# A change to a kernel

A Trainium2 kernel in raw Bass. Each change is traced through the code before it is run; then its result is given, and at the end why.

## The inputs

The reference program's inputs, by name, type and shape:

~~~text
L0_attn_hidden: float32 [8, 1024, 128]
L0_attn_w_norm_in: float32 [128]
L0_attn_w_in_proj: float32 [128, 1544]
L0_attn_conv_w: float32 [256, 1, 4]
L0_attn_conv_b: float32 [256]
L0_attn_w_dt: float32 [8, 256]
L0_attn_b_dt: float32 [256]
L0_attn_A_log: float32 [8]
L0_attn_D: float32 [8]
L0_attn_w_norm_out: float32 [256]
L0_attn_w_out_proj: float32 [256, 128]
L0_ffn_Wg: float32 [128, 8]
L0_ffn_W1: float32 [8, 128, 256]
L0_ffn_b1: float32 [8, 256]
L0_ffn_W2: float32 [8, 256, 128]
L0_ffn_b2: float32 [8, 128]
~~~

## The kernel

This version passes the check below. Parts that the changes do not touch are left out, as marked.

~~~python
from contextlib import ExitStack
import numpy as np
import concourse.bass as bass
from concourse import mybir
ALU = mybir.AluOpType
ACT = mybir.ActivationFunctionType
F32 = mybir.dt.float32
F32R = mybir.dt.float32r
BF16 = mybir.dt.bfloat16
AX = mybir.AxisListType.X
P = 128
BATCH, SEQ, D = 8, 1024, 128
TOK = BATCH * SEQ
TILES = TOK // P
TG = 4
GT = TG * P
GROUPS = TOK // GT
GB = SEQ // GT
DI, NH, HD, NS, KC = 256, 8, 32, 64, 4
NP = NH // 2
HH = NH // 2
SLOTS = 4
NB = DI // P
O_X, O_B, O_C, O_DT = DI, 2 * DI, 2 * DI + NH * NS, 2 * DI + 2 * NH * NS
PROJ = O_DT + NH
WCOLS = O_DT + DI
# ... lines 27 to 30 left out
NE, FH = 8, 256
# ... lines 32 to 35 left out
        self.sem, self.per = nc.alloc_semaphore(name), per
    def of(self, idx, k=None):
        return idx * self.per + (self.per if k is None else k)
def due(idx):
    return not isinstance(idx, int) or idx >= 0
def apart(eng, idx):
    if not isinstance(idx, int):
# ... lines 43 to 45 left out
def build(nc, hidden, w_norm_in, w_in, conv_w, conv_b, w_dt, b_dt, a_log, d_skip, w_norm_out, w_out,
          wg, w1, b1, w2, b2, out):
    xall = nc.alloc_sbuf_tensor("xall", [P, TILES, D], F32)
    banks = [nc.alloc_psum_tensor(f"bank{i}", [P, 512], F32) for i in range(8)]
    with ExitStack() as front_buffers:
        att = attention(nc, front_buffers, xall, banks, hidden, w_norm_in, w_in, conv_w, conv_b, w_dt, b_dt, a_log,
                        d_skip, w_norm_out, w_out)
    with ExitStack() as expert_buffers:
        moe = experts(nc, expert_buffers, xall, banks, att, wg, w1, b1, w2, b2, out)
# ... lines 55 to 75 left out
def static(a, n):
    return slice(a, a + n)
def dynamic(a, n):
    return bass.ds(a, n)
def col(i, w=P):
    return slice(i * w, (i + 1) * w)
def attention(nc, buffers, xall, banks, hidden, w_norm_in, w_in, conv_w, conv_b, w_dt, b_dt, a_log,
              d_skip, w_norm_out, w_out):
    def keep(name, shape, dt=F32):
        return nc.alloc_sbuf_tensor(name, shape, dt)
    def sb(name, shape, dt=F32):
        return buffers.enter_context(nc.sbuf_tensor(name, shape, dt))
    def sig(name, per=1):
        return Signal(nc, name, per)
    PE, DVE, SE, PL = nc.tensor, nc.vector, nc.scalar, nc.gpsimd
    ident = keep("ident", [P, P])
    ones = keep("ones", [P, P])
    zeros = keep("zeros", [P, 1])
    neghalf = keep("neghalf", [P, TG])
    rank = keep("rank", [P, TG, NE])
    sel_a = keep("sel_a", [P, NH], BF16)
    rows1 = keep("rows1", [P, NH, GT], BF16)
    sel_e = keep("sel_e", [P, NB, P], BF16)
    dcol = keep("dcol", [P, NB])
    wo = keep("wo", [P, NB, D])
    s1 = keep("ln1_scale", [P, TILES])
    nb1 = keep("ln1_shift", [P, TILES])
    parts = keep("parts", [P, 2, GT], BF16)
    edec = keep("edec", [P, 2, NB, P])
    tdec = keep("tdec", [P, 2, NP])
    m_flat = keep("m", [P, 2 * NH * P])
    mg_flat = keep("mg", [P, 2 * NH * P])
    m = m_flat[:].rearrange("p (b h l) -> p b h l", b=2, h=NH)
    mg = mg_flat[:].rearrange("p (b h l) -> p b h l", b=2, h=NH)
# ... lines 110 to 117 stand in the diff
    ysq = keep("ysq", [P, 2, NB, P])
    ysum = keep("ysum", [P, 2, P])
    og = keep("og", [P, 2, TG, D + 2])
    pt = keep("pt", [P, 4, TG])
# ... lines 122 to 132 stand in the diff
    st6 = sb("st6", [P, TG, 6])
    mv = sb("mv", [P, TG, 2])
    lnt = sb("lnt", [P, 6, TG])
    thi = sb("thi", [P, GT], F32R)
    tlo = sb("tlo", [P, GT], F32R)
    dtv = sb("dtv", [P, NB, GT])
    dta = sb("dta", [P, NB, GT])
    cs = sb("cs", [NH, GT])
    mid = sb("mid", [NH, GT], BF16)
    xraw = sb("xraw", [P, 2, NB, KC - 1 + GT])
    xsig = sb("xsig", [P, NB, GT])
    zsig = sb("zsig", [P, NB, GT])
    wraw, wf = m_flat[:, 0:PROJ], mg_flat[:, 0:WCOLS]
    wdt_rows, wdt_in_t = m_flat[0:NH, PROJ:PROJ + DI], m_flat[0:NH, PROJ + DI:PROJ + DI + P]
    wo_raw = mg_flat[:, WCOLS:WCOLS + NB * D].rearrange("p (n d) -> p n d", n=NB)
    hsum = sb("hsum", [P, NB, NH])
# ... lines 149 to 154 left out
    alog = sb("alog", [NH, 1])
    ascale = sb("ascale", [NH, 1])
# ... lines 157 to 162 left out
    const_step = sig("pool_constants_built", 1)
# ... lines 164 to 166 left out
    cleared = sig("buffers_cleared", 1)
    ln_stats = sig("ln_stats_ready", 2 * TG)
    coef_step = sig("ln1_coefficient_steps", 10)
    h_ready = sig("h_ready", TG)
    fr_done = sig("front_products_done", 16)
    thi_ready = sig("thi_ready")
    tlo_ready = sig("tlo_ready")
    dtv_ready = sig("dtv_ready", NB)
    dta_ready = sig("softplus_tail_ready", 4)
    dtr_ready = sig("softplus_ready")
    scan_ready = sig("log_decay_scanned", TG)
    rows_ready = [nc.alloc_semaphore(f"log_decay_rows_ready{u}") for u in range(2)]
    part_ready = sig("log_decay_parts_ready", 5)
    xraw_ready = sig("xraw_ready", NB)
    hist_ready = sig("conv_history_ready")
    conv_step = sig("conv_steps", NB * KC + 1)
# ... lines 183 to 190 stand in the diff
    zt_ready = sig("zt_ready")
# ... lines 192 to 198 stand in the diff
    ss_done = sig("state_products_done")
    e_ready = sig("decay_rows_ready", 3)
    m_ready = sig("decays_ready", 2)
    btok_ready = sig("btok_ready")
    xtok_ready = sig("xtok_ready")
    ysq_ready = sig("ysq_ready")
    ysum_ready = sig("y_squares_summed")
    og_ready = sig("og_ready")
    mm_ready = sig("decays_masked", 2)
    xw_ready = sig("xw_ready", 2)
    dec_ready = sig("state_decayed")
    y4_ready = sig("y_gated")
    mg_ready = sig("scores_decayed", 2)
    state_ready = sig("state_ready", 2)
    y_step = sig("y_steps", 4)
    post_pool1 = sig("post_rms", 2)
    xn_ready = sig("xn_ready", TG)
    post_dve1 = sig("post_stats", 3 * TG)
    post_pool2 = sig("post_ln2", 2)
    centred = sig("post_centred", TG)
    x2_ready = sig("x2_ready", TG)
    def fr_uses(f, g):
# ... lines 221 to 227 stand in the diff
                seq.append((("xtr", n // SLOTS), xtok_ready, g * TG + n // SLOTS, 1))
            seq.append(((key,), s, f, k) if f is not None else None)
        return seq
    FRONT = [["h", "dt0", "dt1", "x0"], ["x1", "b0", "b1", "b2"], ["b3", "a", "z0", "z1"], ["c0", "c1", "c2", "c3"]]
    BLOCK = {"dt0": O_DT, "dt1": O_DT + P, "x0": O_X, "x1": O_X + P, "z0": 0, "z1": P}
    BLOCK.update({f"b{j}": O_B + j * P for j in range(NP)})
    BLOCK.update({f"c{j}": O_C + j * P for j in range(NP)})
    FR_INDEX = {k: n for n, k in enumerate(sum(FRONT, []))}
    class Front:
        def __init__(self, g, f, before):
            self.seq, self.before = fr_uses(f, g), before
            self.at = {u[0]: n for n, u in enumerate(self.seq) if u}
        def bank(self, *key):
            return banks[self.at[key] % 2]
        def free(self, eng, *key):
            both = self.before + self.seq
# ... lines 244 to 249 left out
    def load_all(sp):
# ... lines 251 to 265 left out
        for n in range(NB):
            for q in range(P // HD):
                hh = n * (P // HD) + q
                sp.dma_start(dcol[q * HD:(q + 1) * HD, n:n + 1],
                             d_skip[hh:hh + 1].rearrange("(h o) -> h o", o=1).to_broadcast([HD, 1]), **small
# ... lines 271 to 273 left out
    V_LOADS = (6 + NH) * 16
    CONST_IDENT = 3
    def pool_identity(pl):
        PL.memset(neghalf[:], -0.5).then_inc(const_step.sem, 1)
        PL.memset(ident[:], 0.0).then_inc(const_step.sem, 1)
        pl.wait_ge(const_step.sem, 2)
        PL.affine_select(out=ident[:], in_=ident[:], compare_op=ALU.not_equal, fill=1.0, base=0,
                         pattern=[[-1, P]], channel_multiplier=1).then_inc(const_step.sem, 1)
        pl.wait_ge(const_step.sem, CONST_IDENT)
    def pool_selectors(pl):
        PL.memset(sel_a[:], 0.0).then_inc(const_step.sem, 1)
        done = CONST_IDENT + 1
        for k in range(PARTS):
            pl.wait_ge(const_step.sem, done)
            PL.affine_select(out=sel_a[:], in_=sel_a[:], compare_op=ALU.not_equal, fill=1.0, base=-32 * k,
                             pattern=[[-1, NH]], channel_multiplier=1).then_inc(const_step.sem, 1)
            done += 1
        assert done == CONST_HEADS
        for buf in (hsum, sel_e, parts):
            PL.memset(buf[:], 0.0).then_inc(const_step.sem, 1)
            done += 1
        pl.wait_ge(const_step.sem, done)
        for n in range(NB):
            for q in range(P // HD):
                PL.memset(hsum[q * HD:(q + 1) * HD, n, n * 4 + q:n * 4 + q + 1], 1.0).then_inc(const_step.sem, 1)
                done += 1
        for k in range(PARTS):
            pl.wait_ge(const_step.sem, done)
            PL.affine_select(out=parts[:], in_=parts[:], compare_op=ALU.not_equal, fill=1.0, base=-32 * k - NH,
                             pattern=[[0, 2], [0, GT]], channel_multiplier=1).then_inc(const_step.sem, 1)
            for n in range(NB):
                v = sel_e[:, n, :].rearrange("p (q d) -> p q d", d=HD)
                PL.affine_select(out=v, in_=v, compare_op=ALU.not_equal, fill=1.0, base=-32 * k - 4 * n,
                                 pattern=[[-1, P // HD], [0, HD]], channel_multiplier=1).then_inc(const_step.sem, 1)
            done += 1 + NB
        assert done == CONSTS
# ... lines 310 to 316 stand in the diff
    def dve_row_constants(dve, u):
        dve.wait_ge(const_step.sem, CONST_HEADS)
# ... lines 319 to 325 stand in the diff
    def dve_prepare(dve):
        dve.wait_ge(w_loaded, W_LOADS)
        DVE.tensor_scalar(wf[:, 0:O_DT], wraw[:, 0:O_DT], wn_in[:, 0:1], None, ALU.mult).then_inc(prep.sem, 1)
        dve.wait_ge(prep_pe.sem, 1)
        DVE.tensor_copy(wdt_in_t, banks[7][0:NH, 0:P]).then_inc(prep.sem, 1)
        dve.wait_ge(prep_act.sem, 1)
        DVE.tensor_tensor(wlo[:, 0:O_DT], wf[:, 0:O_DT], whi[:, 0:O_DT].bitcast(F32), ALU.subtract
                          ).then_inc(prep.sem, 1)
        dve.wait_ge(prep_pe.sem, 2)
        DVE.tensor_scalar(wf[:, O_DT:WCOLS], banks[6][:, 0:DI], wn_in[:, 0:1], None, ALU.mult
                          ).then_inc(prep.sem, 1)
        dve.wait_ge(prep_act.sem, 2)
        DVE.tensor_tensor(wlo[:, O_DT:WCOLS], wf[:, O_DT:WCOLS], whi[:, O_DT:WCOLS].bitcast(F32), ALU.subtract
                          ).then_inc(prep.sem, 1)
    def dve_prepare_small(dve):
        dve.wait_ge(v_loaded, V_LOADS)
# ... lines 342 to 345 left out
        DVE.tensor_scalar(ascale[:], alog[:], -1.0 / HD, None, ALU.mult).then_inc(prep.sem, 1)
    def pe_prepare(pe):
        pe.wait_ge(const_step.sem, CONST_IDENT)
        pe.wait_ge(w_loaded, W_LOADS)
        PE.transpose(banks[7][0:NH, 0:P], wraw[:, O_DT:PROJ], ident[:]).then_inc(prep_pe.sem, 1)
        pe.wait_ge(prep.sem, 2)
        PE.matmul(banks[6][:, 0:DI], wdt_in_t, wdt_rows, start=True, stop=True).then_inc(prep_pe.sem, 1)
    def act_prepare(act):
        act.wait_ge(prep.sem, 1)
        SE.activation(whi[:, 0:O_DT], wf[:, 0:O_DT], ACT.Copy).then_inc(prep_act.sem, 1)
# ... lines 356 to 358 left out
        SE.activation(whi[:, O_DT:WCOLS], wf[:, O_DT:WCOLS], ACT.Copy).then_inc(prep_act.sem, 1)
        act.wait_ge(v_loaded, V_LOADS)
        SE.activation(alog[:], alog[:], ACT.Exp).then_inc(prep_act.sem, 1)
# ... lines 362 to 406 left out
    def act_h(act, f, par, dyn):
# ... lines 408 to 410 left out
        for i in range(TG):
            x = xall[:, dyn(f * TG + i, 1), :].rearrange("p o d -> p (o d)")
            SE.activation(h[:, par, i, :], x, ACT.Identity, scale=lnt[:, 0, i:i + 1], bias=lnt[:, 1, i:i + 1]
                          ).then_inc(h_ready.sem, 1)
    def pe_front(pe, f, par, fr, i, slot):
        key = FRONT[i][slot]
        bank = fr.bank(key)
        fr.free(pe, key)
        if key == "h":
            pe.wait_ge(h_ready.sem, h_ready.of(f))
            for i in range(TG):
                mm = PE.transpose(bank[:, col(i)], h[:, par, i, :], ident[:])
        elif key == "a":
            if isinstance(f, int) and f == 0:
                pe.wait_ge(const_step.sem, CONSTS)
            pe.wait_ge(dtr_ready.sem, dtr_ready.of(f))
            for n in range(NB):
                mm = PE.matmul(bank[0:NH, :], hsum[:, n, :], dtv[:, n, :], start=n == 0, stop=n == NB - 1)
        else:
            if key == "dt0":
                pe.wait_ge(thi_ready.sem, thi_ready.of(f))
                pe.wait_ge(tlo_ready.sem, tlo_ready.of(f))
                if isinstance(f, int) and f == 0:
                    pe.wait_ge(prep.sem, PREP_PROJ)
            w = slice(BLOCK[key], BLOCK[key] + P)
            PE.matmul(bank[:], whi[:, w], thi[:], start=True, stop=False)
            PE.matmul(bank[:], whi[:, w], tlo[:], start=False, stop=False)
            mm = PE.matmul(bank[:], wlo[:, w], thi[:], start=False, stop=True)
        mm.then_inc(fr_done.sem, 1)
    def fdone(f, key):
        return fr_done.of(f, FR_INDEX[key] + 1)
    def act_front(act, f, par, fr, i, slot):
        key = FRONT[i][slot]
        if key == "h":
# ... lines 445 to 447 left out
            SE.activation(thi[:], fr.bank("h")[:], ACT.Copy).then_inc(thi_ready.sem, 1)
        if key in ("dt0", "dt1"):
# ... lines 450 to 453 left out
            SE.activation(dta[:, n, :], fr.bank(key)[:], ACT.Abs, bias=bdt[:, n:n + 1]).then_inc(dta_ready.sem, 1)
        if key in ("x0", "x1"):
# ... lines 456 to 458 left out
                if due(f - 1):
                    act.wait_ge(hist_ready.sem, hist_ready.of(f - 1))
                if due(f - 2):
                    act.wait_ge(conv_step.sem, conv_step.of(f - 2))
            SE.activation(xraw[:, par, n, KC - 1:], fr.bank(key)[:], ACT.Copy).then_inc(xraw_ready.sem, 1)
            act.wait_ge(dta_ready.sem, dta_ready.of(f, 2 + n))
            if n == 0:
                SE.activation(dta[:], dta[:], ACT.Exp, scale=-1.0).then_inc(dta_ready.sem, 1)
            else:
                SE.activation(dta[:], dta[:], ACT.Ln, bias=1.0).then_inc(dta_ready.sem, 1)
        if key in ("b0", "b1", "b2", "b3"):
            j = int(key[1])
            act.wait_ge(fr_done.sem, fdone(f, key))
            if j == 0 and due(f - 2):
                act.wait_ge(btr_done.sem, btr_done.of((f - 2) * TG + TG - 1))
                act.wait_ge(gg_done.sem, gg_done.of((f - 2) * TG + TG - 1))
# ... lines 475 to 485 stand in the diff
            if n == 0 and due(f - 2):
                act.wait_ge(y4_ready.sem, y4_ready.of((f - 2) * TG + TG - 1))
            SE.activation(zt[par][:, n, :], fr.bank(key)[:], ACT.Copy).then_inc(z_ready.sem, 1)
    def act_x_sigmoid(act, f, par, step):
        if step == 0:
            act.wait_ge(conv_step.sem, conv_step.of(f))
            if due(f - 1):
                act.wait_ge(xt_ready.sem, xt_ready.of(f - 1))
            SE.activation(xsig[:], xt[par][:], ACT.Exp, scale=-1.0).then_inc(xsig_step.sem, 1)
        if step == 1:
            act.wait_ge(xsig_step.sem, xsig_step.of(f, 1))
            SE.activation(xsig[:], xsig[:], ACT.Ln, bias=1.0).then_inc(xsig_step.sem, 1)
        if step == 2:
            act.wait_ge(xsig_step.sem, xsig_step.of(f, 2))
            SE.activation(xsig[:], xsig[:], ACT.Exp, scale=-1.0).then_inc(xsig_step.sem, 1)
    def act_z_sigmoid(act, f, par, step):
        if step == 0:
            act.wait_ge(z_ready.sem, z_ready.of(f))
            if due(f - 1):
                act.wait_ge(zt_ready.sem, zt_ready.of(f - 1))
            SE.activation(zsig[:], zt[par][:], ACT.Exp, scale=-1.0).then_inc(zsig_step.sem, 1)
        if step == 1:
            act.wait_ge(zheld.sem, zheld.of(f))
            SE.activation(zsig[:], zsig[:], ACT.Ln, bias=1.0).then_inc(zsig_step.sem, 1)
# ... lines 510 to 520 stand in the diff
                dve.wait_ge(xraw_ready.sem, xraw_ready.of(f, n + 1))
                src = xraw[:, par, n, k:k + GT]
                if k == 0:
                    DVE.tensor_scalar(xt[par][:, n, :], src, cw[:, n, 0:1], cb[:, n:n + 1], ALU.mult, ALU.add
                                      ).then_inc(conv_step.sem, 1)
                else:
                    dve.wait_ge(conv_step.sem, conv_step.of(f, (k - 1) * NB + n + 1))
                    DVE.scalar_tensor_tensor(out=xt[par][:, n, :], in0=src, scalar=cw[:, n, k:k + 1],
                                             in1=xt[par][:, n, :], op0=ALU.mult, op1=ALU.add
                                             ).then_inc(conv_step.sem, 1)
    def dve_front(dve, f, par, fr, i, slot):
        key = FRONT[i][slot]
        pr = lambda k: parts[32 * k:32 * k + NH, par, :]
        if key == "h":
            dve.wait_ge(thi_ready.sem, thi_ready.of(f))
            if due(f - 1):
                dve.wait_ge(fr_done.sem, fr_done.of(f - 1, 16))
            DVE.tensor_tensor(tlo[:], fr.bank("h")[:], thi[:].bitcast(F32), ALU.subtract).then_inc(tlo_ready.sem, 1)
        if key in ("dt0", "dt1"):
# ... lines 540 to 543 left out
            DVE.tensor_scalar(dtv[:, n, :], fr.bank(key)[:], bdt[:, n:n + 1], 0.0, ALU.add, ALU.max
                              ).then_inc(dtv_ready.sem, 1)
        if key == "x1":
            dve.wait_ge(hist_ready.sem, hist_ready.of(f))
            if isinstance(f, int) and f == 0:
# ... lines 549 to 556 left out
        if key == "a":
            dve.wait_ge(fr_done.sem, fdone(f, "a"))
            if due(f - 1):
                dve.wait_ge(part_ready.sem, part_ready.of(f - 1))
            for i in range(TG):
                DVE.tensor_tensor_scan(cs[:, col(i)], ones[0:NH, :], fr.bank("a")[0:NH, col(i)], 0.0,
                                       ALU.mult, ALU.add).then_inc(scan_ready.sem, 1)
        if key == "z0":
            if isinstance(f, int) and f == 0:
                dve.wait_ge(const_step.sem, CONSTS)
            dve.wait_ge(scan_ready.sem, scan_ready.of(f))
            if due(f - 2):
                dve.wait_ge(ee_done.sem, ee_done.of((f - 2) * TG + TG - 1))
            DVE.tensor_scalar(pr(0), cs[:], ascale[:, 0:1], None, ALU.mult).then_inc(part_ready.sem, 1)
            dve.wait_ge(part_ready.sem, part_ready.of(f, 1))
            DVE.scalar_tensor_tensor(out=cs[:], in0=cs[:], scalar=ascale[:, 0:1], in1=pr(0),
# ... lines 573 to 583 stand in the diff
            dve.wait_ge(part_ready.sem, part_ready.of(f, 2))
            DVE.tensor_copy(mid[:], cs[:]).then_inc(part_ready.sem, 1)
            DVE.tensor_copy(pr(1), cs[:]).then_inc(part_ready.sem, 1)
            dve.wait_ge(part_ready.sem, part_ready.of(f, 3))
            DVE.tensor_tensor(pr(2), cs[:], mid[:], ALU.subtract).then_inc(part_ready.sem, 1)
        if key == "c3":
            dve.wait_ge(xsig_step.sem, xsig_step.of(f))
            DVE.tensor_tensor(xt[par][:], xsig[:], xt[par][:], ALU.mult).then_inc(xt_ready.sem, 1)
    def pool_silu_z(pl, g, par):
        pl.wait_ge(zsig_step.sem, zsig_step.of(g))
        apart(pl, g)
        PL.tensor_tensor(zt[par][:], zsig[:], zt[par][:], ALU.mult).then_inc(zt_ready.sem, 1)
    def pool_history(pl, f, par, first_of_batch):
        if due(f - 2):
            pl.wait_ge(conv_step.sem, conv_step.of(f - 2))
        if first_of_batch:
            apart(pl, f)
            PL.memset(xraw[:, par, :, 0:KC - 1], 0.0).then_inc(hist_ready.sem, 1)
        else:
            if due(f - 1):
                pl.wait_ge(xraw_ready.sem, xraw_ready.of(f - 1))
            apart(pl, f)
            PL.tensor_copy(xraw[:, par, :, 0:KC - 1], xraw[:, 1 - par, :, GT:GT + KC - 1]
                           ).then_inc(hist_ready.sem, 1)
    def pool_softplus(pl, f):
        pl.wait_ge(dta_ready.sem, dta_ready.of(f))
        pl.wait_ge(dtv_ready.sem, dtv_ready.of(f))
        apart(pl, f)
        PL.tensor_tensor(dtv[:], dtv[:], dta[:], ALU.add).then_inc(dtr_ready.sem, 1)
    def pe_decays(pe, t, i, g, par, seq):
        c = col(i)
        if i == 0:
            pe.wait_ge(part_ready.sem, part_ready.of(g))
            pe.wait_ge(rows_ready[par], 16 * PARTS * (seq + 1))
# ... lines 618 to 637 stand in the diff
            pe.wait_ge(xt_ready.sem, xt_ready.of(g))
        fr.free(pe, "xtr", i)
        for n in range(NB):
            mm = PE.transpose(fr.bank("xtr", i)[:, col(n)], xt[par][:, n, c], ident[:])
        mm.then_inc(xtr_done.sem, 1)
        if due(t - 1):
            pe.wait_ge(state_ready.sem, state_ready.of(t - 1))
        for j in range(NP):
            mm = PE.transpose(banks[7][:, col(j)], bt[par][:, j, c], ident[:])
        mm.then_inc(btr_done.sem, 1)
        if due(t - 1):
            pe.wait_ge(y_step.sem, y_step.of(t - 1, 3))
        for n in range(NB):
            PE.matmul(banks[6][:, col(n)], sel_e[:, n, :], parts[:, par, c], start=True, stop=True,
                      skip_group_check=True)
        last = parts[:, par, i * P + P - 1:i * P + P]
        PE.matmul(banks[6][:, DI:DI + NH], last.to_broadcast([P, P]), sel_a[:], start=True, stop=True,
                  skip_group_check=True).then_inc(ee_done.sem, 1)
    def pe_out_tile(pe, t, tp, last=False):
        pe.wait_ge(y4_ready.sem, y4_ready.of(t))
        pe.wait_ge(ysum_ready.sem, ysum_ready.of(t))
        if last:
            pe.wait_ge(state_ready.sem, state_ready.of(t))
        else:
            pe.wait_ge(btok_ready.sem, btok_ready.of(t + 1))
        bank = banks[7]
        for n in range(NB):
            PE.matmul(bank[:, 0:D], y4[:, tp, n, :], wo[:, n, :], start=n == 0, stop=n == NB - 1)
        PE.matmul(bank[:, D:2 * D], ysum[:, tp, :], ones[:], start=True, stop=True).then_inc(oo_done.sem, 1)
    def pe_y(pe, t, i, g, par, tp, first_tile):
# ... lines 668 to 685 stand in the diff
        pe.wait_ge(xw_ready.sem, xw_ready.of(t))
# ... lines 687 to 694 stand in the diff
        for hf in range(2):
            act.wait_ge(dd_done.sem, dd_done.of(t, hf + 1))
            if hf == 0 and due(t - 2):
                act.wait_ge(mg_ready.sem, mg_ready.of(t - 2))
                act.wait_ge(xw_ready.sem, xw_ready.of(t - 2))
            SE.activation(m[:, tp, hf * HH:(hf + 1) * HH, :], banks[2 + hf][:].rearrange("p (h l) -> p h l", l=P),
                          ACT.Exp).then_inc(m_ready.sem, 1)
    def act_turned(act, t, i, tp, fr):
        act.wait_ge(xtr_done.sem, xtr_done.of(t))
        if due(t - 2):
            act.wait_ge(yy_done.sem, yy_done.of(t - 2))
            act.wait_ge(xw_ready.sem, xw_ready.of(t - 2))
        SE.activation(xtok[:, tp, :], fr.bank("xtr", i)[:, 0:DI], ACT.Copy).then_inc(xtok_ready.sem, 1)
        act.wait_ge(btr_done.sem, btr_done.of(t))
        if due(t - 2):
            act.wait_ge(ss_done.sem, ss_done.of(t - 2))
        SE.activation(btok[:, tp, :], banks[7][:], ACT.Copy).then_inc(btok_ready.sem, 1)
# ... lines 712 to 715 left out
        SE.activation(edec[:, tp, :, :], banks[6][:, 0:DI].rearrange("p (n l) -> p n l", l=P),
                      ACT.Exp).then_inc(e_ready.sem, 1)
        for q in range(2):
            rows = slice(q * NS, (q + 1) * NS)
            SE.activation(tdec[rows, tp, :], banks[6][rows, DI + q:DI + NH:2], ACT.Exp).then_inc(e_ready.sem, 1)
    def act_square(act, t, tp):
# ... lines 722 to 724 left out
        SE.activation(ysq[:, tp, :, :], y4[:, tp, :, :], ACT.Square).then_inc(ysq_ready.sem, 1)
    def act_out(act, t, i, par, g):
# ... lines 727 to 730 left out
        SE.activation(og[:, par, i, 0:D + 1], banks[7][:, 0:D + 1], ACT.Copy).then_inc(og_ready.sem, 1)
    def pool_squares(pl, t, tp):
        pl.wait_ge(ysq_ready.sem, ysq_ready.of(t))
        if due(t - 2):
            pl.wait_ge(oo_done.sem, oo_done.of(t - 2))
        apart(pl, t)
        PL.tensor_tensor(ysum[:, tp, :], ysq[:, tp, 0, :], ysq[:, tp, 1, :], ALU.add).then_inc(ysum_ready.sem, 1)
    def pool_tile(pl, t, i, g, par, tp, first_tile):
        for hf in range(2):
            v = m[:, tp, hf * HH:(hf + 1) * HH, :]
            pl.wait_ge(m_ready.sem, m_ready.of(t, hf + 1))
            apart(pl, t)
            PL.affine_select(out=v, in_=v, compare_op=ALU.is_ge, fill=0.0, base=0, pattern=[[0, HH], [1, P]],
                             channel_multiplier=-1).then_inc(mm_ready.sem, 1)
        if not first_tile:
            pool_squares(pl, t - 1, 1 - tp)
        pl.wait_ge(xtok_ready.sem, xtok_ready.of(t))
        if due(t - 2):
            pl.wait_ge(ss_done.sem, ss_done.of(t - 2))
# ... lines 750 to 765 stand in the diff
            pl.wait_ge(zt_ready.sem, zt_ready.of(g))
        pl.wait_ge(y_step.sem, y_step.of(t))
        if due(t - 2):
            pl.wait_ge(oo_done.sem, oo_done.of(t - 2))
        apart(pl, t)
        PL.tensor_tensor(y4[:, tp, :, :], y1[:], zt[par][:, :, col(i)], ALU.mult).then_inc(y4_ready.sem, 1)
    def dve_scores(dve, t, tp):
        if due(t - 2):
            dve.wait_ge(yy_done.sem, yy_done.of(t - 2))
        for hf in range(2):
            heads = slice(hf * HH, (hf + 1) * HH)
            dve.wait_ge(gg_done.sem, gg_done.of(t, hf + 1))
            dve.wait_ge(mm_ready.sem, mm_ready.of(t, hf + 1))
            DVE.tensor_tensor(mg[:, tp, heads, :], banks[4 + hf][:].rearrange("p (h l) -> p h l", l=P),
                              m[:, tp, heads, :], ALU.mult).then_inc(mg_ready.sem, 1)
    def dve_y(dve, t, i, par, tp):
        dve.wait_ge(yy_done.sem, yy_done.of(t))
        dve.wait_ge(e_ready.sem, e_ready.of(t))
        if due(t - 1):
            dve.wait_ge(y4_ready.sem, y4_ready.of(t - 1))
        DVE.tensor_tensor(y1[:], banks[6][:, DI:2 * DI].rearrange("p (n l) -> p n l", l=P), edec[:, tp, :, :],
                          ALU.mult).then_inc(y_step.sem, 1)
        for n in range(NB):
            DVE.scalar_tensor_tensor(out=y2[:, n, :], in0=xt[par][:, n, col(i)], scalar=dcol[:, n:n + 1],
                                     in1=banks[6][:, col(n)], op0=ALU.mult, op1=ALU.add).then_inc(y_step.sem, 1)
        dve.wait_ge(y_step.sem, y_step.of(t, 3))
        DVE.tensor_tensor(y1[:], y1[:], y2[:], ALU.add).then_inc(y_step.sem, 1)
    def dve_state(dve, t, tp, last_of_batch):
        dve.wait_ge(ss_done.sem, ss_done.of(t))
        dve.wait_ge(dec_ready.sem, dec_ready.of(t))
# ... lines 796 to 806 stand in the diff
        apart(pl, g)
        PL.tensor_scalar(pt[:, 0, :], og[:, par, :, D], 1.0 / DI, RMS_EPS, ALU.mult, ALU.add
                         ).then_inc(post_pool1.sem, 1)
        pl.wait_ge(post_pool1.sem, post_pool1.of(g, 1))
        apart(pl, g)
        PL.tensor_tensor(pt[:, 1, :], pt[:, 0, :], neghalf[:], ALU.pow).then_inc(post_pool1.sem, 1)
    def dve_xn(dve, g, dyn):
        if due(g - 1):
            dve.wait_ge(x2_ready.sem, x2_ready.of(g - 1))
        for i in range(TG):
            t1 = dyn(g * TG + i, 1)
            DVE.tensor_scalar(ob[:, i, :], xall[:, t1, :].rearrange("p o d -> p (o d)"), s1[:, t1], nb1[:, t1],
                              ALU.mult, ALU.add).then_inc(xn_ready.sem, 1)
    def dve_post1(dve, g, par):
        dve.wait_ge(post_pool1.sem, post_pool1.of(g))
        for i in range(TG):
# ... lines 823 to 850 left out
    def run(eng, what, b, u, last, moe=None):
        g = b * GB + u
        dyn = static if isinstance(b, int) else dynamic
        par = u
        ahead = not (last and u == GB - 1)
        f = g + 1 if ahead else None
        prior = fr_uses(g, g - 1 if not (isinstance(g, int) and g == 0) else None)
        if isinstance(g, int) and g == 0:
            prior = [x for x in prior if x]
        fr = Front(g, f, prior)
        norm = not (last)
        for i in range(TG):
            t, tp = g * TG + i, i % 2
            what(eng, t=t, i=i, g=g, f=f, par=par, tp=tp, fr=fr, dyn=dyn, norm=norm, moe=None if ahead else moe, seq=b,
                 end_of_batch=u == GB - 1 and i == TG - 1, begin=isinstance(t, int) and t == 0, fu=(u + 1) % GB)
# ... lines 866 to 919 left out
    def dve_body(dve, t, i, g, f, par, tp, fr, dyn, norm, moe, seq, end_of_batch, begin, fu):
        has_post = not (isinstance(g, int) and g == 0)
# ... lines 922 to 944 left out
        if i == 0 and has_post and not (isinstance(g, int) and g == 1):
# ... lines 946 to 950 left out
    def pool_body(pl, t, i, g, f, par, tp, fr, dyn, norm, moe, seq, end_of_batch, begin, fu):
        pool_tile(pl, t, i, g, par, tp, begin)
        has_post = not (isinstance(g, int) and g == 0)
# ... lines 954 to 977 left out
    def tensor_program(pe, moe):
        pe_prepare(pe)
        fr = Front(None, 0, [])
        for i in range(TG):
            for slot in range(SLOTS):
                pe_front(pe, 0, 0, fr, i, slot)
        pe.wait_ge(cleared.sem, CLEARED + 1)
        pe.wait_ge(const_step.sem, ALL_CONSTS)
# ... lines 986 to 988 left out
    def scalar_program(act, moe):
        act.preload_act_table_set("natural_log_exp_and_others")
        act_prepare(act)
        fr = Front(None, 0, [])
        for i in range(TG):
            for slot in range(SLOTS):
                act_front(act, 0, 0, fr, i, slot)
                if i == 2 and slot == 0:
# ... lines 997 to 999 left out
                if i == 2 and slot == SLOTS - 1:
# ... lines 1001 to 1006 left out
        act.wait_ge(const_step.sem, ALL_CONSTS)
# ... lines 1008 to 1010 left out
    def vector_program(dve, moe):
# ... lines 1012 to 1019 left out
        fr = Front(None, 0, [])
        for i in range(TG):
            for slot in range(SLOTS):
                dve_front(dve, 0, 0, fr, i, slot)
                if i == 0 and slot == 0:
                    dve_row_constants(dve, 0)
        dve_row_constants(dve, 1)
        dve.wait_ge(const_step.sem, ALL_CONSTS)
        dve.wait_ge(loaded1, 16)
        over_sequences(dve, dve_body, moe)
        moe.dve_route_a(dve, 0)
        dve_post2(dve, G_LAST - 1, static)
        dve_xn(dve, G_LAST, static)
        moe.dve_route_b(dve, 0)
        moe.dve_route_c(dve, 0, 0)
        dve_post1(dve, G_LAST, 1)
        dve_post1_stats(dve, G_LAST)
    def dve_finish(dve):
        dve_post2(dve, G_LAST, static)
    def gpsimd_program(pl, moe):
        pool_identity(pl)
        pool_norm(pl, 0, static)
        moe.pool_constants(pl)
        pool_history(pl, 0, 0, True)
# ... lines 1044 to 1050 stand in the diff
        pool_squares(pl, T_LAST, T_LAST % 2)
        pool_post1(pl, G_LAST, 1)
        pool_post2(pl, G_LAST)
    def row_copies(sp, b, u):
        g = GB * b + u
        sp.wait_ge(part_ready.sem, part_ready.of(g))
        if due(g - 2):
            sp.wait_ge(dd_done.sem, dd_done.of((g - 2) * TG + TG - 1))
        for k in range(PARTS):
            sp.dma_start(rows[u][32 * k + NH:32 * k + NH + 1, :, :], parts[32 * k:32 * k + NH, u, :]
                         ).then_inc(rows_ready[u], 16)
    def sync_program(sp):
        load_all(sp)
        for u in range(GB):
            sp.wait_ge(cleared.sem, CLEARED + 1 + u)
            row_copies(sp, 0, u)
        with sp.Fori(1, BATCH) as b:
# ... lines 1068 to 1072 left out
        sp.wait_ge(ctd_ready.sem, ctd_ready.of(G_LAST))
# ... lines 1074 to 1092 left out
def experts(nc, buffers, xall, banks, att, wg_d, w1_d, b1_d, w2_d, b2_d, out):
    def sb(name, shape, dt=F32):
        return buffers.enter_context(nc.sbuf_tensor("moe_" + name, shape, dt))
    def sig(name, per=1):
        return Signal(nc, "moe_" + name, per)
    PE, DVE, SE, PL = nc.tensor, nc.vector, nc.scalar, nc.gpsimd
    ident, neghalf = att.ident, att.neghalf
    up_banks, down_banks, turn_bank, logit_bank = banks[2:6], banks[6:8], banks[0], banks[1]
# ... lines 1101 to 1114 left out
    thi = sb("t_hi", [P, 2, GT], F32R)
    tlo = sb("t_lo", [P, 2, GT], F32R)
    tf = sb("t", [P, GT])
# ... lines 1118 to 1120 left out
    hid = sb("hid", [P, 2, FB, GT])
# ... lines 1122 to 1128 left out
    const_step = sig("ranks_made", 1)
# ... lines 1130 to 1157 left out
    def pool_constants(pl):
        for e in range(NE):
            PL.memset(rank[:, :, e:e + 1], float(NE - e)).then_inc(const_step.sem, 1)
    def act_prepare(act):
        act.wait_ge(loaded, LOADS)
        SE.activation(w1hi[:], w1f[:], ACT.Copy).then_inc(prep_act.sem, 1)
# ... lines 1164 to 1170 left out
    def pe_first(pe):
        pe.wait_ge(loaded, LOADS)
        pe.wait_ge(att.xtok_ready.sem, att.xtok_ready.of(att.t_last))
        PE.transpose(logit_bank[:, 0:NE * FB], b1row[:], ident[0:NE * FB, 0:NE * FB]).then_inc(prep_pe.sem, 1)
# ... lines 1175 to 1177 left out
    def dve_stats(dve, f, dyn):
        if isinstance(f, int) and f == 0:
# ... lines 1180 to 1211 left out
    def pe_turn(pe, f):
# ... lines 1213 to 1216 left out
        for i in range(TG):
            mm = PE.transpose(turn_bank[:, col(i)], h[:, i, :], ident[:])
        mm.then_inc(turned.sem, 1)
    def act_turned(act, f, par):
# ... lines 1221 to 1223 left out
        SE.activation(thi[:, par, :], turn_bank[:], ACT.Copy).then_inc(thi_ready.sem, 1)
        if due(f - 1):
            act.wait_ge(logits.sem, logits.of(f - 1))
        SE.activation(tf[:], turn_bank[:], ACT.Copy).then_inc(tf_ready.sem, 1)
# ... lines 1228 to 1234 left out
    def pe_logits(pe, f):
# ... lines 1236 to 1238 left out
        for i in range(TG):
            mm = PE.matmul(logit_bank[:, i * NE:(i + 1) * NE], tf[:, col(i)], wg[:], start=True, stop=True,
                           skip_group_check=True)
        mm.then_inc(logits.sem, 1)
    def wide(v):
        return v.rearrange("p (t o) -> p t o", o=1).to_broadcast([P, TG, NE])
# ... lines 1245 to 1254 left out
    def act_exp(act, f):
# ... lines 1256 to 1258 left out
        SE.activation(route[:, 1], route[:, 0], ACT.Exp).then_inc(exp_ready.sem, 1)
    def dve_route_b(dve, f):
        d, e, r = route[:, 0], route[:, 1], lambda k: route[:, 2 + k]
        dve.wait_ge(route_a.sem, route_a.of(f))
        if isinstance(f, int) and f == 0:
            dve.wait_ge(const_step.sem, const_step.of(0, NE))
        DVE.scalar_tensor_tensor(out=r(0), in0=d, scalar=0.0, in1=rank[:], op0=ALU.is_equal,
                                 op1=ALU.mult).then_inc(route_b.sem, 1)
# ... lines 1267 to 1271 left out
        DVE.scalar_tensor_tensor(out=r(2), in0=r(1), scalar=-1e30, in1=d, op0=ALU.mult,
                                 op1=ALU.add).then_inc(route_b.sem, 1)
# ... lines 1274 to 1300 left out
    def pe_up(pe, g, par, e):
# ... lines 1302 to 1304 left out
        for n in range(FB):
            k = e * FB + n
            bank = up_banks[k % 4]
# ... lines 1308 to 1312 left out
            w = slice(n * P, (n + 1) * P)
            PE.matmul(bank[:], w1hi[:, e, w], thi[:, par, :], start=True, stop=False)
            PE.matmul(bank[:], w1hi[:, e, w], tlo[:, par, :], start=False, stop=False)
            PE.matmul(bank[:], w1lo[:, e, w], thi[:, par, :], start=False, stop=True).then_inc(up_done.sem, 1)
    def act_hidden(act, g, e):
        for n in range(FB):
# ... lines 1319 to 1322 left out
            SE.activation(hid[:, e % 2, n, :], up_banks[k % 4][:], ACT.Relu, bias=b1[:, k:k + 1]
                          ).then_inc(hid_ready.sem, 1)
    def pe_down(pe, g, e):
        bank = down_banks[e % 2]
# ... lines 1327 to 1333 left out
        for i in range(TG):
            for n in range(FB):
                mm = PE.matmul(bank[:, col(i)], hid[:, e % 2, n, col(i)], w2[:, e, n, :], start=n == 0,
                               stop=n == FB - 1, skip_group_check=True)
        mm.then_inc(down_done.sem, 1)
    DVE_B2 = (3, 4)
    def pool_bias(pl, g, par):
# ... lines 1341 to 1344 left out
        for e in [e for e in range(NE) if e not in DVE_B2]:
            b = b2[:, e, :].rearrange("p (o d) -> p o d", o=1).to_broadcast([P, TG, D])
            s = scores[:, par, :, e:e + 1].to_broadcast([P, TG, D])
# ... lines 1348 to 1359 left out
    def dve_mix(dve, g, par, e, last=False):
# ... lines 1361 to 1366 left out
        for i in range(TG):
            y, s = down_banks[e % 2][:, col(i)], scores[:, par, i, e:e + 1]
# ... lines 1369 to 1388 left out
    def dve_post1(dve, g, par, last=False):
# ... lines 1390 to 1410 left out
    def dve_post2(dve, g, par, b, dyn):
# ... lines 1412 to 1416 left out
        if not (isinstance(b, int) and b == 0):
# ... lines 1418 to 1424 left out
        g, par = 2 * b + u, u
# ... lines 1426 to 1436 left out
        g, par = 2 * b + u, u
# ... lines 1438 to 1444 left out
        g, par = 2 * b + u, u
# ... lines 1446 to 1484 left out
    def sync_program(sp):
# ... lines 1486 to 1489 left out
        sp.dma_start(b2[:], b2_d.rearrange("(o e) d -> o e d", o=1).to_broadcast([P, NE, D])).then_inc(loaded, 16)
# ... lines 1491 to 1554 left out
~~~

## The check

Each version is built for the chip and then run in the instruction-level simulator with its race detector on. The run must end, and the outputs must be finite and agree with the reference within bounds. A version can fail by a data race, a semaphore race, a deadlock, NaN or inf, wrong values, a read of memory that it has not written, or a refusal by the build. The simulator fills memory that was never written with NaN and refuses most reads of bytes that still belong to an earlier tile.

## Change 1, to the kernel above

~~~diff
--- before.py
+++ after.py
@@ -110,8 +110,8 @@
     btok = keep("btok", [P, 2, NP * P])
     xtok = keep("xtok", [P, 2, DI])
     xw = keep("xw", [P, 2, DI])
-    state = keep("state", [P, 2, NP, HD])
-    decayed = keep("decayed", [P, NP, HD])
+    state = keep("state", [P, 2, NP, 2, HD])
+    decayed = keep("decayed", [P, NP, 2, HD])
     y1 = keep("y1", [P, NB, P])
     y2 = keep("y2", [P, NB, P])
     y4 = keep("y4", [P, 2, NB, P])
@@ -122,11 +122,11 @@
     ob = keep("ob", [P, TG, D])
     pst6 = keep("pst6", [P, TG, 6])
     pmv = keep("pmv", [P, TG, 2])
-    bt1, ct1 = keep("bt1", [P, NP, GT]), keep("ct1", [P, NP, TG, 2, P])
+    bt1, ct1 = keep("bt1", [P, NP, GT]), keep("ct1", [P, NP, GT])
     xt1, zt1 = keep("xt1", [P, NB, GT]), keep("zt1", [P, NB, GT])
     rows = [sb("rows0", [P, NH, GT], BF16), rows1]
     bt = [sb("bt0", [P, NP, GT]), bt1]
-    ct = [sb("ct0", [P, NP, TG, 2, P]), ct1]
+    ct = [sb("ct0", [P, NP, GT]), ct1]
     xt = [sb("xt0", [P, NB, GT]), xt1]
     zt = [sb("zt0", [P, NB, GT]), zt1]
     h = sb("h", [P, 2, TG, D])
@@ -183,8 +183,8 @@
     xsig_step = sig("x_sigmoid_steps", 3)
     xt_ready = sig("xt_ready")
     bt_ready = sig("bt_ready", NP)
-    cta_ready = sig("c_by_act_ready", 6)
-    ctd_ready = sig("c_by_dve_ready", 2)
+    cta_ready = sig("c_by_act_ready", 3)
+    ctd_ready = sig("c_by_dve_ready")
     zsig_step = sig("z_sigmoid_steps", 3)
     zheld = sig("z_held")
     z_ready = sig("z_ready", NB)
@@ -192,7 +192,7 @@
     btr_done = sig("b_turned")
     xtr_done = sig("x_turned")
     dd_done = sig("log_decays_done", 2)
-    gg_done = sig("scores_done", 2)
+    gg_done = sig("scores_done")
     ee_done = sig("decay_rows_done")
     oo_done = sig("out_projected")
     yy_done = sig("y_products_done")
@@ -221,7 +221,7 @@
         products = [("h", tlo_ready, 1), ("dt0", dtv_ready, 1), ("dt1", dtv_ready, 2), ("x0", xraw_ready, 1),
                     ("x1", xraw_ready, 2), ("b0", bt_ready, 1), ("b1", bt_ready, 2), ("b2", bt_ready, 3),
                     ("b3", bt_ready, 4), ("a", scan_ready, TG), ("z0", z_ready, 1), ("z1", z_ready, 2),
-                    ("c0", cta_ready, 2), ("c1", ctd_ready, 2), ("c2", cta_ready, 4), ("c3", cta_ready, 6)]
+                    ("c0", cta_ready, 1), ("c1", ctd_ready, 1), ("c2", cta_ready, 2), ("c3", cta_ready, 3)]
         seq = []
         for n, (key, s, k) in enumerate(products):
             if g is not None and n % SLOTS == SLOTS // 2:
@@ -310,7 +310,7 @@
     CONST_HEADS = CONST_IDENT + 1 + PARTS
     CONSTS = CONST_HEADS + 3 + NB * 4 + PARTS * (1 + NB)
     CLEARED = 2
-    ALL_CONSTS = CONSTS + 3
+    ALL_CONSTS = CONSTS + 1
     def dve_clear(dve):
         DVE.memset(ones[:], 1.0).then_inc(cleared.sem, 1)
         DVE.memset(state[:], 0.0).then_inc(cleared.sem, 1)
@@ -319,7 +319,6 @@
         heads = sel_a[:].rearrange("p (h o) -> p h o", o=1).to_broadcast([P, NH, GT])
         DVE.tensor_scalar(rows[u][:], heads, -1.0, None, ALU.mult).then_inc(cleared.sem, 1)
     def pool_clear(pl):
-        PL.memset(ct[1][:], 0.0).then_inc(const_step.sem, 1)
         PL.memset(og[:], 0.0).then_inc(const_step.sem, 1)
     PREP_PROJ = 5
     PREP = PREP_PROJ + NB + 1
@@ -475,11 +474,9 @@
             SE.activation(bt[par][:, j, :], fr.bank(key)[:], ACT.Copy).then_inc(bt_ready.sem, 1)
         if key in ("c0", "c2", "c3"):
             act.wait_ge(fr_done.sem, fdone(f, key))
-            if key == "c0" and isinstance(f, int) and f == 0:
-                act.wait_ge(const_step.sem, CONSTS + 1)
             if key == "c0" and due(f - 2):
                 act.wait_ge(yy_done.sem, yy_done.of((f - 2) * TG + TG - 1))
-            split_c(SE.copy, int(key[1]), par, fr, cta_ready)
+            SE.copy(ct[par][:, int(key[1]), :], fr.bank(key)[:]).then_inc(cta_ready.sem, 1)
         if key in ("z0", "z1"):
             n = int(key[1])
             act.wait_ge(fr_done.sem, fdone(f, key))
@@ -510,11 +507,6 @@
         if step == 2:
             act.wait_ge(zsig_step.sem, zsig_step.of(f, 2))
             SE.activation(zsig[:], zsig[:], ACT.Exp, scale=-1.0).then_inc(zsig_step.sem, 1)
-    def split_c(copy, j, par, fr, ready):
-        for q in range(2):
-            rows = slice(q * NS, (q + 1) * NS)
-            copy(ct[par][rows, j, :, q, :], fr.bank(f"c{j}")[rows, :].rearrange("p (t l) -> p t l", l=P)
-                 ).then_inc(ready.sem, 1)
     def dve_conv(dve, f, par, taps):
         for k in taps:
             for n in range(NB):
@@ -573,11 +565,9 @@
                                      op0=ALU.mult, op1=ALU.subtract).then_inc(part_ready.sem, 1)
         if key == "c1":
             dve.wait_ge(fr_done.sem, fdone(f, "c1"))
-            if isinstance(f, int) and f == 0:
-                dve.wait_ge(const_step.sem, CONSTS + 1)
             if due(f - 2):
                 dve.wait_ge(yy_done.sem, yy_done.of((f - 2) * TG + TG - 1))
-            split_c(DVE.tensor_copy, 1, par, fr, ctd_ready)
+            DVE.tensor_copy(ct[par][:, 1, :], fr.bank("c1")[:]).then_inc(ctd_ready.sem, 1)
         if key == "c0":
             dve.wait_ge(zsig_step.sem, zsig_step.of(f, 1))
             DVE.tensor_scalar(zsig[:], zsig[:], EXP_MAX, None, ALU.min).then_inc(zheld.sem, 1)
@@ -618,20 +608,22 @@
         for hf in range(2):
             if due(t - 1):
                 pe.wait_ge(m_ready.sem, m_ready.of(t - 1, hf + 1))
-            PE.matmul(banks[2 + hf][:], parts[:, par, c], rows[par][:, hf * HH:(hf + 1) * HH, c], start=True,
+            PE.matmul(banks[2 + hf][:], parts[:, par, c], rows[par][:, hf::2, c], start=True,
                       stop=True).then_inc(dd_done.sem, 1)
     def pe_scores(pe, t, i, g, par, hf):
         if i == 0 and hf == 0:
             pe.wait_ge(bt_ready.sem, bt_ready.of(g))
             pe.wait_ge(cta_ready.sem, cta_ready.of(g))
             pe.wait_ge(ctd_ready.sem, ctd_ready.of(g))
-        bank = banks[4 + hf]
-        if due(t - 1):
-            pe.wait_ge(mg_ready.sem, mg_ready.of(t - 1, hf + 1))
-        for j in range(2):
-            mm = PE.matmul(bank[:, col(j, 2 * P)], bt[par][:, 2 * hf + j, col(i)],
-                           ct[par][:, 2 * hf + j, i, :, :], start=True, stop=True)
-        mm.then_inc(gg_done.sem, 1)
+        if hf == 0 and due(t - 1):
+            pe.wait_ge(mg_ready.sem, mg_ready.of(t - 1))
+        for j in (2 * hf, 2 * hf + 1):
+            for q in range(2):
+                half = slice(q * NS, (q + 1) * NS)
+                mm = PE.matmul(banks[4 + q][:, col(j)], bt[par][half, j, col(i)], ct[par][half, j, col(i)],
+                               start=True, stop=True, skip_group_check=True)
+        if hf == 1:
+            mm.then_inc(gg_done.sem, 1)
     def pe_turns(pe, t, i, g, par, fr):
         c = col(i)
         if i == 0:
@@ -668,18 +660,19 @@
         pe.wait_ge(xtok_ready.sem, xtok_ready.of(t))
         pe.wait_ge(e_ready.sem, e_ready.of(t))
         pe.wait_ge(mg_ready.sem, mg_ready.of(t, 1))
-        for hd in range(NH):
-            if hd == HH:
+        for slot in range(NH):
+            if slot == HH:
                 pe.wait_ge(mg_ready.sem, mg_ready.of(t, 2))
+            hd = 2 * (slot % HH) + slot // HH
             q, n = hd % 4, hd // 4
-            PE.matmul(banks[6][q * HD:(q + 1) * HD, col(n)], xtok[:, tp, hd * HD:(hd + 1) * HD], mg[:, tp, hd, :],
+            PE.matmul(banks[6][q * HD:(q + 1) * HD, col(n)], xtok[:, tp, hd * HD:(hd + 1) * HD], mg[:, tp, slot, :],
                       start=True, stop=True, skip_group_check=True)
         if due(t - 1):
             pe.wait_ge(state_ready.sem, state_ready.of(t - 1))
         for hd in range(NH):
             q, n = hd % 4, hd // 4
             mm = PE.matmul(banks[6][q * HD:(q + 1) * HD, DI + n * P:DI + (n + 1) * P],
-                           state[:, 1 - tp, hd // 2, :], ct[par][:, hd // 2, i, hd % 2, :],
+                           state[:, 1 - tp, hd // 2, hd % 2, :], ct[par][:, hd // 2, col(i)],
                            start=True, stop=True, skip_group_check=True)
         mm.then_inc(yy_done.sem, 1)
         pe.wait_ge(btok_ready.sem, btok_ready.of(t))
@@ -687,8 +680,8 @@
         if due(t - 1):
             pe.wait_ge(og_ready.sem, og_ready.of(t - 1))
         for j in range(NP):
-            n = j // 2
-            mm = PE.matmul(banks[7][:, col(j)], btok[:, tp, col(j)], xw[:, tp, col(n)], start=True, stop=True,
+            mm = PE.matmul(banks[7][:, col(j, 2 * HD)], btok[:, tp, col(j)], xw[:, tp, col(j, 2 * HD)], start=True,
+                           stop=True,
                            skip_group_check=True)
         mm.then_inc(ss_done.sem, 1)
     def act_decays(act, t, tp):
@@ -750,16 +743,17 @@
         for hf in range(2):
             pl.wait_ge(mm_ready.sem, mm_ready.of(t, hf + 1))
             apart(pl, t)
-            PL.tensor_tensor(xw[:, tp, col(hf)].rearrange("p (h d) -> p h d", d=HD),
-                             xtok[:, tp, col(hf)].rearrange("p (h d) -> p h d", d=HD),
+            PL.tensor_tensor(xw[:, tp, :].rearrange("p (h d) -> p h d", d=HD)[:, hf::2, :],
+                             xtok[:, tp, :].rearrange("p (h d) -> p h d", d=HD)[:, hf::2, :],
                              m[:, tp, hf * HH:(hf + 1) * HH, P - 1:P].to_broadcast([P, HH, HD]),
                              ALU.mult).then_inc(xw_ready.sem, 1)
         pl.wait_ge(e_ready.sem, e_ready.of(t))
         if due(t - 1):
             pl.wait_ge(state_ready.sem, state_ready.of(t - 1))
         apart(pl, t)
-        PL.tensor_tensor(decayed[:], state[:, 1 - tp, :, :],
-                         tdec[:, tp, :].rearrange("p (j o) -> p j o", o=1).to_broadcast([P, NP, HD]),
+        PL.tensor_tensor(decayed[:].rearrange("p j q d -> p j (q d)"),
+                         state[:, 1 - tp, :, :, :].rearrange("p j q d -> p j (q d)"),
+                         tdec[:, tp, :].rearrange("p (j o) -> p j o", o=1).to_broadcast([P, NP, 2 * HD]),
                          ALU.mult).then_inc(dec_ready.sem, 1)
     def pool_gate(pl, t, i, g, par, tp):
         if i == 0:
@@ -796,11 +790,10 @@
         for q in range(2):
             rows = slice(q * NS, (q + 1) * NS)
             if last_of_batch:
-                DVE.memset(state[rows, tp, :, :], 0.0).then_inc(state_ready.sem, 1)
+                DVE.memset(state[rows, tp, :, q, :], 0.0).then_inc(state_ready.sem, 1)
                 continue
-            s = banks[7][rows, :].rearrange("p (n k d) -> p n k d", n=NB, d=HD)[:, :, q:q + 7:6, :]
-            DVE.tensor_tensor(state[rows, tp, :, :].rearrange("p (n j) d -> p n j d", n=2), s,
-                              decayed[rows, :, :].rearrange("p (n j) d -> p n j d", n=2),
+            s = banks[7][rows, 0:DI].rearrange("p (j k d) -> p j k d", k=2, d=HD)[:, :, q, :]
+            DVE.tensor_tensor(state[rows, tp, :, q, :], s, decayed[rows, :, q, :],
                               ALU.add).then_inc(state_ready.sem, 1)
     def pool_post1(pl, g, par):
         pl.wait_ge(og_ready.sem, og_ready.of(g * TG + TG - 1))
@@ -1044,7 +1037,6 @@
         pool_selectors(pl)
         pool_norm(pl, 1, static)
         pool_softplus(pl, 0)
-        PL.memset(ct[0][:], 0.0).then_inc(const_step.sem, 1)
         pool_clear(pl)
         pl.wait_ge(cleared.sem, CLEARED)
         over_sequences(pl, pool_body, moe)
~~~

### Trace

1. The diff, hunk by hunk.
 - `state` becomes [P,2,NP,2,HD]; `decayed` becomes [P,NP,2,HD].
 - `ct0` and `ct1` become [P,NP,GT].
 - `cta_ready` goes from 6 to 3 per group, `ctd_ready` from 2 to 1, `gg_done` from 2 to 1 per tile.
 - `fr_uses`: the c0..c3 counts become 1, 1, 2, 3.
 - `ALL_CONSTS` becomes `CONSTS + 1`; both `ct` memsets go.
 - `act_front`, `dve_front`: one full copy of c per block; `split_c` and the `CONSTS + 1` waits go.
 - `pe_decays`: heads `hf::2` into bank 2+hf.
 - `pe_scores`: K=64 halves, bank 4+q, columns j; `gg_done` is raised only when hf is 1.
 - `pe_y`: slot order, state indexed by hd%2, compact `ct`.
 - State products: 64 columns per j in bank 7.
 - Pool: `xw` heads `hf::2`, `decayed` over 64 columns.
 - `dve_state`: writes block q on partition half q.

2. Are the smaller signal counts consistent on the front side? ACT copies c0, c2, c3 and increments `cta_ready` once each, giving 3; `fr_uses` names 1, 2, 3 for them. DVE copies c1 once, `ctd_ready` 1. `pe_scores` waits `cta_ready.of(g)` = 3g+3 and `ctd_ready.of(g)` = g+1. Both are reached.

3. Do the removed constant waits leave bytes unwritten? The old code needed zeros in `ct` because only half of each q block was written. `ct[par][:, j, :]` is now written on all 128 partitions over 512 columns by a copy, for j = 0, 2, 3 by ACT and 1 by DVE. `pool_clear` now holds only the `og` memset, so Pool's increments total CONSTS + 1, which equals `ALL_CONSTS`.

4. Where do the zeros now live? In `pe_y` a K=128 product takes `state[:, 1 - tp, hd // 2, hd % 2, :]`, so the partitions of the other head must be zero. `DVE.memset(state[:], 0.0)` in `dve_clear` fills the whole tensor, and `dve_state` writes only `state[rows, tp, :, q, :]` with rows of half q. The off-diagonal blocks stay 0 for the whole run. `decayed` is written whole and only its diagonal blocks are read.

5. Does the head permutation agree everywhere? `rows[par][:, hf::2, c]` puts heads hf, hf+2, hf+4, hf+6 in bank 2+hf, so slot hf*4+j holds head 2j+hf. Scores: bank 4+q, column block j, halves q of bt and ct block j, which is head 2j+q. `pe_y` computes `hd = 2 * (slot % HH) + slot // HH`: slot 0 gives 0, slot 3 gives 6, slot 4 gives 1, slot 7 gives 7. `xw` takes heads `hf::2` with `m` slots hf*4..hf*4+3. These agree.

6. State products: `col(j, 2 * HD)` for j = 0..3 covers columns 0..255 of bank 7. The btok block j has rows for heads 2j and 2j+1, the xw columns are the same two heads, and the view `"p (j k d)"` at k=q picks head 2j+q on rows of half q. The shapes are [64,4,32] on all three operands.

7. Are the K=64 matmuls legal? Stationary and moving operands both begin at partition 0 or 64. The Trainium skill says matmuls from different row tiles may not access one PSUM bank at the same time. Here q=0 writes only bank 4 and q=1 only bank 5, so the two row tiles never share a bank. Each product is a single `start=True, stop=True` on its own columns, and by the skill's PSUM page a first-matmul flag clears bits and leaves data, so earlier columns survive.

8. Bank 4 and bank 5 are both written by the hf=0 call now. The wait `mg_ready.of(t - 1)` = 2t asks for both DVE reads of the previous tile, so the reuse is ordered.

9. Who waits on `gg_done`? `act_front` at b0 waits `gg_done.of((f - 2) * TG + TG - 1)`, with no k, so it follows the new per. The other printed waiter is `dve_scores`, which no hunk touches: `dve.wait_ge(gg_done.sem, gg_done.of(t, hf + 1))`. `Signal.of` returns `idx * self.per + k`. With per = 2 that was 2t+1 and 2t+2. With per = 1 it is t+1 for hf=0 and t+2 for hf=1.

10. Is t+2 reached in time? At t=0, `pe_scores(0, hf=0)` raises nothing and `pe_scores(0, hf=1)` raises `gg_done` to 1. DVE at hf=0 waits for 1 and passes, reads bank 4 and raises `mg_ready` to 1. DVE at hf=1 waits for `gg_done` >= 2. Only the scores of tile 1 can supply that.

11. Can PE reach tile 1's increment? `pe_scores(1, hf=0)` holds the line `pe.wait_ge(mg_ready.sem, mg_ready.of(t - 1))`, which is `mg_ready` >= 2. `mg_ready` stands at 1, and its second increment is the very DVE instruction that is stuck. The increment in `pe_scores(1, hf=1)` lies behind that wait in the PE stream. Separately, `pe_y(0)` waits `mg_ready.of(0, 2)` = 2 at slot 4, so it stops too.

12. Does the order in the left-out PE body matter? The lines of that body are not shown. The guard `if i == 0 and hf == 0` for bt and ct points to hf=0 being first, and an in-order queue then leaves no route to the second increment. No other printed line increments `gg_done`.

13. Middle and last tiles would fare the same: at t=20 the second wait asks for 22 with 21 raised. At the last tile t=63 it asks for 65, while only 64 increments exist in the whole run, so that wait can never be met under any body order.

14. Does something fail sooner? The layouts, shapes and banks in steps 2 to 8 show no race or refused operand, and no NaN can come from the compact `ct`. SBUF use shrinks, since the two ct buffers lose 16 KiB each per partition against about 1.5 KiB of growth in state and decayed.

15. Forecast: the run should stop in the first tile, with DVE waiting for `gg_done` 2 and PE waiting for `mg_ready` 2. The wait is certain on every schedule; the remainder of the rewrite looks consistent.

Verdict before the run: it deadlocks (chance of passing: 3 in 100).

### Result

The version deadlocked.

~~~text
DeadlockException: Deadlock detected!
simulate(): machine quiescent with 56 timeline(s) still parked — deadlock:
  core 0 I-309: parked on SemWait { wait: SyncWait { sync_type: semaphore, id: 154, ant_name: Some("scores_decayed"), wait_mode: sem_ge_imm, wait_value: Some(2), wait_reg: None }, receive_overhead_ns: 29 }
  core 0 I-3438: parked on SemWait { wait: SyncWait { sync_type: semaphore, id: 137, ant_name: Some("log_decays_done"), wait_mode: sem_ge_imm, wait_value: Some(3), wait_reg: None }, receive_overhead_ns: 8 }
[cut]
~~~

## Trying a fix

Steps 9 to 11 found this: `scores_decayed` (`mg_ready`) is parked at 2, and `log_decays_done` at 3 is ACT awaiting tile 1; the message is cut before DVE. `dve_scores` needs the once-per-tile count t+1 for both halves; `gg_done.of(t)` supplies it and keeps one increment.

~~~diff
--- before.py
+++ after.py
@@ -769,5 +769,5 @@
         for hf in range(2):
             heads = slice(hf * HH, (hf + 1) * HH)
-            dve.wait_ge(gg_done.sem, gg_done.of(t, hf + 1))
+            dve.wait_ge(gg_done.sem, gg_done.of(t))
             dve.wait_ge(mm_ready.sem, mm_ready.of(t, hf + 1))
             DVE.tensor_tensor(mg[:, tp, heads, :], banks[4 + hf][:].rearrange("p (h l) -> p h l", l=P),
~~~

Both halves now wait for t+1, raised by the last score product, after every write to banks 4 and 5. DVE can then raise `mg_ready` to 2t+2 without help from tile t+1. The other printed waiter already follows the new count. The remaining risk lies in left-out waits and in the smaller buffers, which move the expert tensors over other bytes and could expose a race. The printed head order and shapes agree, so a pass is likely. Chance of passing: 84 in 100.

The patched version passed the check.

The run confirms that waiting for `gg_done.of(t)` in both halves ends the deadlock; the patched version was not run on a chip. The patch cures the fault. For `hf == 0` the count was already t + 1, so only the second half's wait changes, and nothing of the change is given up. The run exposed no race from the smaller buffers, but no run tested the other hunks alone.

## Why change 1 failed

A count given to `Signal.of` must match the increments that the producer makes per index. Before the change the same DVE line was protected by `per` 2 and one increment per `hf` call of `pe_scores`.

One increment is enough for both halves because it sits on the last score matmul, and the Trainium skill's TensorE page says matmuls complete in program order. A chip would hang too, since the missing increments do not depend on timing.

The trace in hindsight. The forecast was right. Steps 9 to 11 decided it.

One number is false. Step 14 says "the two ct buffers lose 16 KiB each per partition". Each went from 4·4·2·128 fp32, 16 KiB, to 4·512 fp32, 8 KiB, so each loses 8 KiB and the pair 16 KiB. The direction holds.

Step 12 rested on the left-out PE body, though step 13's 65 against 64 needs no such order. The patched version's pass leaves the head order, the zero blocks and the dropped `ct` memsets without a failure in the simulator.

To carry over. When a signal's `per` or its number of increments changes, recompute every `of(idx, k)` on it, including waits in functions the diff does not touch, and compare each value with the increments that can come before it.
